# A change to a kernel

A Trainium2 kernel in raw Bass. Each change is traced through the code before it is run; then its result is given, and at the end why.

## The inputs

From the reference program:

~~~python
kernel_name = 'mk_xattn_ffn_d1_seqx_r4_0ca18f'
~~~

The reference program's inputs, by name, type and shape:

~~~text
x: float32 [16, 128, 1024]
ctx_4096: float32 [16, 128, 1024]
L0_xattn_Wq: float32 [512, 128]
L0_xattn_Wk: float32 [512, 128]
L0_xattn_Wv: float32 [512, 128]
L0_xattn_Wo: float32 [128, 512]
L0_xattn_bo: float32 [128]
L0_xattn_g: float32 [1, 128, 1]
L0_ffn_Wq: float32 [64, 1024]
L0_ffn_Wr: float32 [48, 64]
L0_ffn_aux_keys: float32 [256, 64]
L0_ffn_aux_values: float32 [256, 1024]
L0_ffn_Wvd: float32 [64, 1024]
L0_ffn_Wvu: float32 [1024, 64]
L0_ffn_Wu1: float32 [256, 1024]
L0_ffn_bu1: float32 [256]
L0_ffn_Wu2: float32 [1, 256]
L0_ffn_bu2: float32 [1]
L0_ffn_gate_w1: float32 []
L0_ffn_gate_bias: float32 []
L0_ffn_log_rel: float32 [256]
~~~

## The kernel

This version passes the check below. Parts that the changes do not touch are left out, as marked.

~~~python
import concourse.bass as bass
from concourse import mybir
from contextlib import ExitStack
F32 = mybir.dt.float32
F32R = mybir.dt.float32r
ALU = mybir.AluOpType
ACT = mybir.ActivationFunctionType
AX = mybir.AxisListType.X
P = 128
B = 16
C = 128
N = 1024
H, DH = 8, 64
HD = H * DH
T = HD // P
J = N // P
HALF = N // 2
PAIR = 2 * H
EARLY = 8
YB = 4
BY_VECTOR = 2
BLK = 32
QUAD = P // BLK
MOVED = 16 * QUAD * QUAD
LN_EPS = 1e-5
NORM_FLOOR = 1e-24
BOT, RDIM, NSLOT, TOPK, VB = 64, 48, 256, 8, 64
UH = N // 4
UQ = UH + BOT
NEG = -3.0e38
TAU_LOW, TAU_HIGH, EARLY_EXIT = 0.5, 2.0, 0.05
def wait(engine, sem, value):
    if value > 0:
        engine.wait_ge(sem, value)
def place(h):
    return (h % 2) * (H // 2) + h // 2
def attention_ffn_kernel(nc, x, ctx_rows, ctx_cols, WqT_raw, WkT_raw, Wv_rows, WoT_rows, bo_row, g_col, Wuq_cols,
# ... lines 38 to 40 left out
    with ctx:
        def sb(name, shape, dt=F32, scope=ctx):
            return scope.enter_context(nc.sbuf_tensor(name, shape, dt))
        def sem(name):
            return ctx.enter_context(nc.semaphore(name))
        X = sb("x_all", [P, B, N])
        ident = sb("ident", [P, P])
        ones = sb("ones", [P, P])
        half_neg = sb("half_neg", [P, B])
        mv2 = sb("mv2", [P, B, 2])
        rstd2 = sb("rstd2", [P, B, 1])
        nb2 = sb("nb2", [P, B, 1])
        VV = sb("VV", [P, NSLOT // P, P])
        scoreB = sb("scoreB", [P, 2 * NSLOT])
# ... lines 55 to 59 left out
        bo_bc = sb("bo_bc", [P, C])
        g_in = sb("g_in", [P, 1])
        gs = sb("gs", [P, 1])
# ... lines 63 to 65 left out
        nkm = sb("nkm", [P, T])
# ... lines 67 to 80 left out
        ctx_in = sb("ctx_in", [P, N], scope=att)
        ctx_hi = sb("ctx_hi", [P, 2, N], F32R, att)
        ctx_lo = sb("ctx_lo", [P, 2, N], F32R, att)
        WkT = [sb(f"WkT{s}", [P, HD], F32R, att) for s in ("_hi", "_lo")]
        ek = sb("ek", [P, 2, N], scope=att)
# ... lines 86 to 88 left out
        WqT = [sb(f"WqT{s}", [P, HD], F32R, att) for s in ("_hi", "_lo")]
# ... lines 90 to 92 left out
        U = sb("U", [P, H, C], scope=att)
# ... lines 94 to 96 left out
        WqT_in, WkT_in = stage[:, 0:HD], stage[:, HD:2 * HD]
        Wv_in = stage[:, 2 * HD:3 * HD].rearrange("p (t c) -> p t c", t=T)
        WoT_in = stage[:, 3 * HD:4 * HD].rearrange("p (t c) -> p t c", t=T)
        stage2 = X[:, B - 4:, :].rearrange("p b n -> p (b n)")
        valuesT = stage2[:, 0:2 * N].rearrange("p (j s) -> p j s", j=J)
        WvdT = stage2[:, 2 * N:2 * N + HD].rearrange("p (j d) -> p j d", j=J)
        keysT = stage2[0:BOT, 2 * N + HD:2 * N + HD + NSLOT]
        WrT = stage2[0:BOT, 3 * N:3 * N + RDIM]
        Wr_in = stage2[0:RDIM, 3 * N + 64:3 * N + 64 + BOT]
        rkT = stage2[0:RDIM, 3 * N + 256:3 * N + 256 + NSLOT]
        ffn = ExitStack()
        Wuq_in = sb("Wuq_in", [P, J, UQ], scope=ffn)
        WuqT = [sb(f"WuqT{s}", [P, J, UQ], F32R, ffn) for s in ("_hi", "_lo")]
        q_rows = sb("q_rows", [P, B, P], scope=ffn)
        hbuf = sb("hbuf", [P, 2, N], scope=ffn)
        bu1 = sb("bu1", [P, UH], scope=ffn)
        hT = [sb(f"hT{s}", [P, 2, J, C], F32R, ffn) for s in ("_hi", "_lo")]
        Wu2 = sb("Wu2", [P, UH], scope=ffn)
        units = sb("units", [P, 2, UH], scope=ffn)
# ... lines 116 to 122 stand in the diff
        half3 = sb("half3", [P, 3], scope=ffn)
        varh = sb("varh", [P, B], scope=ffn)
        logv = sb("logv", [P, B], scope=ffn)
        logsum = sb("logsum", [P, 1], scope=ffn)
        logmean = sb("logmean", [P, 1], scope=ffn)
        logrec = sb("logrec", [P, 1], scope=ffn)
        normv = sb("normv", [P, B], scope=ffn)
# ... lines 130 to 140 left out
        zT = sb("zT", [P, 2, C], F32R, ffn)
# ... lines 142 to 144 left out
        ffn.close()
# ... lines 146 to 148 left out
        q_slot = ps("q_slot", [P, N])
        k_slot = ps("k_slot", [P, N])
        turn = ps("turn", [P, N])
# ... lines 152 to 157 stand in the diff
            return 4 * (b - B - 1) + i
        small = [gm[:, :], ob[:, :]]
        w_psum = turn[:, 0:NSLOT]
# ... lines 161 to 170 stand in the diff
        x_in = [sem(f"x_in{k}") for k in range(2)]
        ctx_loaded = sem("ctx_loaded")
        ctxT_in = [sem(f"ctxT_in{k}") for k in range(2)]
        wuq_in = sem("wuq_in")
        ffn_in = sem("ffn_in")
        wvu_in = sem("wvu_in")
        out_stored = [sem(f"out_stored{k}") for k in range(YB)]
        consts = sem("consts")
        k_weights = sem("k_weights")
        q_weights = sem("q_weights")
        gs_done = sem("gs_done")
        u_prod = sem("u_prod")
        u_done = sem("u_done")
        vv_prod = sem("vv_prod")
        vv_copied = sem("vv_copied")
        rk_prod = sem("rk_prod")
        rk_copied = sem("rk_copied")
        b1_prod = sem("b1_prod")
        score_ready = sem("score_ready")
        score_zeros = sem("score_zeros")
# ... lines 191 to 198 left out
        ctx_hi_done = sem("ctx_hi_done")
        ctx_lo_done = sem("ctx_lo_done")
        k_prod = sem("k_prod")
        k_max = sem("k_max")
        k_exp = sem("k_exp")
        k_T = sem("k_T")
        k_moved = [sem(f"k_moved{k}") for k in range(2)]
# ... lines 206 to 222 left out
        bo_halved = sem("bo_halved")
# ... lines 224 to 235 left out
        wuq_hi = sem("wuq_hi")
        wuq_lo = sem("wuq_lo")
        query_ones = sem("query_ones")
        half3_done = sem("half3_done")
        varh_step = sem("varh_step")
# ... lines 241 to 252 left out
        rows_T = sem("rows_T")
        query_done = sem("query_done")
# ... lines 255 to 261 left out
        scores = sem("scores")
# ... lines 263 to 265 left out
        logits_ready = sem("logits_ready")
# ... lines 267 to 272 left out
        wvu_hi = sem("wvu_hi")
# ... lines 274 to 281 left out
        PERIODS = B + 3
        TABLES, FFN_DMAS = 5, 5
        def has(b):
            return 0 <= b < B
        @block.sync
        def _(sp):
# ... lines 288 to 296 left out
            def move_k(b, half):
                sp.wait_ge(k_T, 4 * b + 2 * half + 2)
                wait(sp, g_prod, 2 * (b - 1) + half + 1)
                for q in range(QUAD):
                    for a in range(QUAD):
                        sp.dma_start(ekT[q * BLK:(q + 1) * BLK, 2 * half:2 * half + 2, a, :],
                                     kt[a * BLK:(a + 1) * BLK, 2 * half:2 * half + 2,
                                        q * J * BLK:(q + 1) * J * BLK]).then_inc(k_moved[half], 16)
# ... lines 305 to 328 stand in the diff
                move_k(b, 0)
                if b >= 2:
# ... lines 331 to 334 left out
            for half in range(2):
# ... lines 336 to 355 left out
            for k in range(YB):
                sp.wait_ge(out_stored[k], 16 * (B // YB + (k >= YB - BY_VECTOR)))
        @block.tensor
        def _(pe):
            def product(dst, lhs, rhs):
                nc.tensor.matmul(dst, lhs[0], rhs[0], start=True, stop=False)
                nc.tensor.matmul(dst, lhs[1], rhs[0], start=False, stop=False)
# ... lines 363 to 372 stand in the diff
                pe.wait_ge(x_split, b + 1)
                wait(pe, q_sub, 4 * b + i)
                for n in range(2):
                    rows = slice((2 * i + n) * P, (2 * i + n + 1) * P)
                    last = product(q_slot[:, n * HALF:(n + 1) * HALF],
                                   [xn_hi[:, b % 2, rows], xn_lo[:, b % 2, rows]], [w[:, :] for w in WqT])
                last.then_inc(q_prod, 1)
            def q_turn(b, i):
                pe.wait_ge(q_mul, 4 * b + i + 1)
                for t in range(T):
                    for n in range(2):
                        last = nc.tensor.transpose(turn[:, (2 * t + n) * P:(2 * t + n + 1) * P],
                                                   qs_sb[:, i % 2, n * HALF + t * P:n * HALF + (t + 1) * P],
                                                   ident[:, :])
                last.then_inc(q_T, 1)
            def g_part(b, half, js):
                if js[0] == 0:
# ... lines 390 to 397 stand in the diff
                    last = nc.tensor.matmul(gm[:, cols], ctxT[:, b % 2, j, :], ekT[:, 2 * half:2 * half + 2, :, j * BLK:(j + 1) * BLK],
                                            start=(j == 0), stop=(j == J - 1))
                if js[-1] == J - 1:
                    last.then_inc(g_prod, 1)
            def m_product(b):
                pe.wait_ge(g_copied, b + 1)
                for h in range(H):
                    r = DH * (h % 2)
                    last = nc.tensor.matmul(gm[r:r + DH, (h // 2) * C:(h // 2 + 1) * C],
                                            g_sb[:, h * DH:(h + 1) * DH], U[:, place(h), :], start=True, stop=True)
                last.then_inc(m_prod, 1)
            def o_pair(b, i):
                pe.wait_ge(q_copied, 4 * b + i + 1)
# ... lines 411 to 417 stand in the diff
                    for t in range(T):
                        last = nc.tensor.matmul(ob[:, (j % 4) * C:(j % 4 + 1) * C],
                                                q_hd[:, t, j * P:(j + 1) * P], mt_sb[:, b % 2, t, :],
                                                start=(t == 0), stop=(t == T - 1))
                last.then_inc(o_prod, 1)
            def o_turn(b):
                pe.wait_ge(o_scaled, b + 1)
                for j in range(J):
                    last = nc.tensor.transpose(turn[:, j * P:(j + 1) * P], o_sb[:, b % 2, j, :], ident[:, :])
                last.then_inc(o_T, 1)
            def head_products():
# ... lines 429 to 435 stand in the diff
                pe.wait_ge(table_in, 16 * TABLES)
                for s in range(NSLOT // P):
                    for j in range(J):
# ... lines 439 to 448 stand in the diff
                wait(pe, hT_lo_done, b - 1)
                for j in range(J):
                    last = nc.tensor.transpose(slot[k][:, j * P:(j + 1) * P], hbuf[:, k, j * P:(j + 1) * P],
                                               ident[:, :])
                last.then_inc(h_T, 1)
            def hidden_products(b, k):
# ... lines 455 to 460 left out
                for j in range(J):
                    for n, (a, c) in enumerate(((0, 0), (1, 0), (0, 1))):
                        last = nc.tensor.matmul(dst[:, 0:UQ], hT[a][:, k, j, :], WuqT[c][:, j, :],
                                                start=(j == 0 and n == 0), stop=(j == J - 1 and n == 2))
                last.then_inc(units_prod, 1)
# ... lines 466 to 472 stand in the diff
                nc.tensor.matmul(score_psum(b), query[:, b, :], scoreB[:, :], start=True, stop=True).then_inc(scores, 1)
            def hidden_step(b):
                if b == EARLY + 5:
                    pe.wait_ge(logsum_done, 1)
                    pe.wait_ge(query_done, 2 * (b - EARLY - 1))
# ... lines 478 to 482 left out
                if b < B:
                    if b == 0:
                        pe.wait_ge(mt_copied, 2 * B)
                        pe.wait_ge(wuq_hi, 1)
# ... lines 487 to 493 stand in the diff
                        pe.wait_ge(o_copied, 2 * B)
# ... lines 495 to 507 stand in the diff
            def take_turn(user, b, i=0):
                if used:
# ... lines 510 to 516 stand in the diff
                for i in range(4):
# ... lines 518 to 538 stand in the diff
                        take_turn(o_turn, e)
# ... lines 540 to 550 stand in the diff
                        h_transpose(0, 0)
                    if early_step(b, i) >= 0:
                        hidden_step(early_step(b, i))
            for b in range(EARLY, B + 1):
                hidden_step(b)
# ... lines 556 to 562 left out
            def z_product(b, k):
                pe.wait_ge(wT_copied, b + 1)
                wait(pe, z_split, b)
                for s in range(NSLOT // P):
                    last = nc.tensor.matmul(z_psum, VV[:, s, :], wT[:, k, s, :], start=(s == 0),
                                            stop=(s == NSLOT // P - 1))
                last.then_inc(z_prod, 1)
            def f_product(b, k):
# ... lines 571 to 573 left out
                wait(pe, f_scaled, b - 1)
# ... lines 575 to 582 stand in the diff
            pe.wait_ge(query_done, B)
# ... lines 584 to 591 stand in the diff
                    w_transpose(i - 1, (i - 1) % 2)
# ... lines 593 to 595 left out
        def _(act):
# ... lines 597 to 600 left out
            def x_layernorm(b):
                act.wait_ge(x_rstd, b + 1)
                act.wait_ge(x_nb, b + 1)
                wait(act, x_split, b)
                wait(act, l2_sum, b - 2)
                nc.scalar.activation(xn[:, :], X[:, b, :], ACT.Identity, bias=nb[:, :],
                                     scale=rstd[:, :]).then_inc(x_norm, 1)
            def x_high(b):
                act.wait_ge(x_norm, b + 1)
                wait(act, q_prod, 4 * (b - 1))
                nc.scalar.copy(xn_hi[:, b % 2, :], xn[:, :]).then_inc(x_hi, 1)
            def k_exponential(b, i):
# ... lines 613 to 619 stand in the diff
                wait(act, m_prod, b)
                nc.scalar.copy(g_sb[:, :], gm[:, :]).then_inc(g_copied, 1)
            def q_exponential(b, i):
                act.wait_ge(q_sub, 4 * b + i + 1)
                nc.scalar.activation(qs_sb[:, i % 2, :], qs_sb[:, i % 2, :], ACT.Exp).then_inc(q_exp, 1)
# ... lines 625 to 652 left out
            def unit_sum(b, k):
                act.wait_ge(gelu_weighted, b + 1)
                nc.scalar.activation(units[:, k, :], units[:, k, :], ACT.Identity,
                                     accum_out=learned[:, b, :]).then_inc(learned_done, 1)
            def hidden_step(b):
# ... lines 658 to 663 left out
                if has(b - 1):
# ... lines 665 to 676 stand in the diff
                act.wait_ge(come, 16)
# ... lines 678 to 683 stand in the diff
                    if i == 0 and has(e):
# ... lines 685 to 687 left out
                    qb, qi = (p, i - 1) if i else (o, 3)
                    if has(qb):
                        q_exponential(qb, qi)
# ... lines 691 to 693 left out
                        ctx_high(b + 1)
# ... lines 695 to 713 stand in the diff
                    if b == B and i == 3:
                        for half in range(2):
                            act.wait_ge(k_moved[half], MOVED * B)
                        h_scale(0, 0)
                        h_scale(1, 1)
                    if early_step(b, i) >= 0:
                        hidden_step(early_step(b, i))
# ... lines 721 to 735 left out
            def f_scale(b, k):
# ... lines 737 to 739 left out
                nc.scalar.mul(y_out[:, b % YB, :], slot[k][:, :], oscale[:, b, :]).then_inc(f_scaled, 1)
            for i in range(1, B + 2 + BY_VECTOR):
# ... lines 742 to 747 stand in the diff
                                         scale=0.5).then_inc(gate_tanh, 1)
                if i == 2:
                    act.wait_ge(gate_arg, 1)
                    nc.scalar.activation(gb[:, :], ga[:, :], ACT.Tanh, bias=half3[:, 2:3],
                                         scale=half3[:, 1:2]).then_inc(gate_tanh, 1)
# ... lines 753 to 759 left out
        def _(pool):
            def ctx_low(b):
                pool.wait_ge(ctx_hi_done, b + 1)
                nc.gpsimd.tensor_tensor(ctx_lo[:, b % 2, :], ctx_in[:, :], ctx_hi[:, b % 2, :].bitcast(F32),
                                        ALU.subtract).then_inc(ctx_lo_done, 1)
            def rstd_pow(b):
                pool.wait_ge(x_mv, b + 1)
                wait(pool, x_norm, b)
                wait(pool, x_nb, b)
                nc.gpsimd.tensor_scalar(ve[:, :], mv1[:, 1:2], LN_EPS, None, ALU.add).then_inc(x_ve, 1)
                pool.wait_ge(x_ve, b + 1)
                nc.gpsimd.tensor_tensor(rstd[:, :], ve[:, :], half_neg[:, 0:1], ALU.pow).then_inc(x_rstd, 1)
            def x_low(b):
                pool.wait_ge(x_hi, b + 1)
                nc.gpsimd.tensor_tensor(xn_lo[:, b % 2, :], xn[:, :], xn_hi[:, b % 2, :].bitcast(F32),
                                        ALU.subtract).then_inc(x_split, 1)
# ... lines 776 to 788 left out
            def rstd2_pow(b):
# ... lines 790 to 792 left out
                nc.gpsimd.tensor_tensor(rstd2[:, b, :], ve2[:, :], half_neg[:, 0:1], ALU.pow).then_inc(rstd2_done, 1)
# ... lines 794 to 797 left out
            nc.gpsimd.memset(ones[:, :], 1.0).then_inc(consts, 1)
# ... lines 799 to 820 stand in the diff
                            pool.wait_ge(k_moved[half], MOVED * B)
                        nc.gpsimd.memset(q_rows[:, :, BOT:P], 1.0).then_inc(query_ones, 1)
                    if early_step(b, i) >= 0:
                        hidden_sum(early_step(b, i))
            rstd2_pow(B - 1)
            for b in range(EARLY, B):
# ... lines 827 to 833 stand in the diff
                pool.wait_ge(y_done, b + 1)
# ... lines 835 to 837 left out
        def _(dve):
            V = nc.vector
            def x_statistics(b):
                dve.wait_ge(x_in[b % 2], 16 * (b // 2 + 1))
                for s in range(2):
                    V.bn_stats(st1[:, 6 * s:6 * s + 6], X[:, b, s * HALF:(s + 1) * HALF]).then_inc(x_stats, 1)
                dve.wait_ge(x_stats, 2 * (b + 1))
                wait(dve, x_nb, b)
                wait(dve, x_rstd, b)
                V.bn_aggr(mv1[:, :], st1[:, :]).then_inc(x_mv, 1)
            def x_bias(b):
                dve.wait_ge(x_rstd, b + 1)
                wait(dve, x_norm, b)
                V.scalar_tensor_tensor(nb[:, :], mv1[:, 0:1], -1.0, rstd[:, :], ALU.mult,
# ... lines 852 to 858 stand in the diff
                V.transpose(kt[:, i, :], ek[:, i % 2, :]).then_inc(k_T, 1)
            def k_scale(b):
                dve.wait_ge(k_exp, 4 * (b + 1))
                V.reciprocal(krec[:, :], ksum[:, b % 2, :]).then_inc(krec_done, 1)
                dve.wait_ge(krec_done, b + 1)
                wait(dve, mt_copied, 2 * b)
                V.tensor_scalar_mul(kscale[:, :], krec[:, :], float(DH) ** -0.5).then_inc(kscale_done, 1)
            def mt_scale(b):
                dve.wait_ge(m_prod, b + 1)
                dve.wait_ge(kscale_done, b + 1)
                dve.wait_ge(bo_halved, 1)
                wait(dve, o_prod, 4 * (b - 1))
                V.scalar_tensor_tensor(mt_sb[:, b % 2, 0, :], gm[:, 0:C], kscale[:, 0:1], bo_bc[:, :], ALU.mult,
                                       ALU.add).then_inc(mt_copied, 1)
                V.tensor_tensor(mt_sb[:, b % 2, 1:T, :], gm[:, C:].rearrange("p (t c) -> p t c", c=C),
                                kscale[:, 1:T].unsqueeze(2).broadcast_to([P, T - 1, C]),
                                ALU.mult).then_inc(mt_copied, 1)
# ... lines 876 to 885 left out
            def q_reciprocal(b, i):
                n = 4 * b + i
                dve.wait_ge(q_exp, n + 1)
                wait(dve, q_rec, n)
                V.tensor_reduce(qsum[:, :], qs_sb[:, i % 2, :].rearrange("p (m d) -> p m d", d=DH), AX,
                                ALU.add).then_inc(q_sum, 1)
                dve.wait_ge(q_sum, n + 1)
                wait(dve, q_mul, n - 1)
                V.reciprocal(qrec[:, i % 2, :], qsum[:, :]).then_inc(q_rec, 1)
            def norm_sum(b):
                dve.wait_ge(o_squared, b + 1)
                wait(dve, rn_pow, b)
                V.tensor_reduce(l2[:, :], sq_sb, AX, ALU.add).then_inc(l2_sum, 1)
            def residual(b):
                dve.wait_ge(o_T, b + 1)
                V.scalar_tensor_tensor(X[:, b, :], turn[:, :], gs[:, :], X[:, b, :], ALU.mult,
                                       ALU.add).then_inc(x1_done, 1)
            def statistics(b):
                dve.wait_ge(x1_done, b + 1)
                wait(dve, mv2_done, b)
                for s in range(2):
                    V.bn_stats(st2[:, 6 * s:6 * s + 6], X[:, b, s * HALF:(s + 1) * HALF]).then_inc(stats2, 1)
                dve.wait_ge(stats2, 2 * (b + 1))
                V.bn_aggr(mv2[:, b, :], st2[:, :]).then_inc(mv2_done, 1)
            def scale_bias(b):
                dve.wait_ge(rstd2_done, b + 1)
                dve.wait_ge(mv2_done, b + 1)
                V.scalar_tensor_tensor(nb2[:, b, :], mv2[:, b, 0:1], -1.0, rstd2[:, b, :], ALU.mult,
                                       ALU.mult).then_inc(nb2_done, 1)
            def hT_low(b, k):
                dve.wait_ge(hT_hi_done, b + 1)
                wait(dve, units_prod, b - 1)
                V.tensor_tensor(hT[1][:, k, :, :], slot[k][:, :].rearrange("p (j c) -> p j c", j=J),
                                hT[0][:, k, :, :].bitcast(F32), ALU.subtract).then_inc(hT_lo_done, 1)
            def unit_bias(b, k):
                dve.wait_ge(units_prod, b + 1)
                wait(dve, learned_done, b - 1)
                V.tensor_tensor(units[:, k, :], unit_psum(b)[:, 0:UH], bu1[:, :], ALU.add).then_inc(units_biased, 1)
            def query_rows(b):
# ... lines 925 to 1016 stand in the diff
                dve.wait_ge(normv_step, 1)
                V.reciprocal(logrec[:, :], logmean[:, :]).then_inc(normv_step, 1)
                dve.wait_ge(normv_step, 2)
                V.tensor_scalar(varh[:, :], logv[:, :], logrec[:, :], 0.5, ALU.mult, ALU.mult).then_inc(normv_step, 1)
                dve.wait_ge(normv_step, 3)
                V.tensor_scalar_add(normv[:, :], varh[:, :], 1.25).then_inc(normv_step, 1)
# ... lines 1023 to 1065 left out
            def finish(b, k):
# ... lines 1067 to 1069 left out
                wait(dve, out_stored[b % YB], 16 * (b // YB))
                for half in range(2):
# ... lines 1072 to 1088 stand in the diff
                if i == 2:
                    gate_value()
# ... lines 1091 to 1118 left out
        "Wvd_cols": tiles(a["L0_ffn_Wvd"].T),
        "values_cols": tiles(a["L0_ffn_aux_values"].T),
# ... lines 1121 to 1144 left out
~~~

## The check

Each version is built for the chip and then run in the instruction-level simulator with its race detector on. The run must end, and the outputs must be finite and agree with the reference within bounds. A version can fail by a data race, a semaphore race, a deadlock, NaN or inf, wrong values, a read of memory that it has not written, or a refusal by the build. The simulator fills memory that was never written with NaN and refuses most reads of bytes that still belong to an earlier tile. The race detector takes semaphore waits and drains, with what follows from them, as order. Queue order serves between TensorE's matmuls and transposes, except in the row-tile case below; on another engine it does not order a compute instruction's write after an earlier compute instruction's read, whatever the distance. It also counts as data races, when nothing orders them, two engines on one PSUM bank and 32-partition quadrant, reads included; two matmuls from different row tiles of one tiling mode into one bank and quadrant; and two Pool instructions in which different Q7 cores both read or both write the same 16 partitions, the cores being counted from each operand's start partition. A wait on an engine's compute instruction covers its earlier compute instructions. Most reads of SBUF or PSUM bytes last written under another tensor's name are refused, padding included.

## Change 1, to the kernel above

~~~diff
--- before.py
+++ after.py
@@ -116,7 +116,7 @@
         query = sb("query", [P, B, C], scope=ffn)
         WvuT_in = sb("WvuT_in", [P, N], scope=ffn)
         WvuT_hi = sb("WvuT_hi", [P, N], F32R, ffn)
-        WvuT_lo = sb("WvuT_lo", [VB, N], F32R, ffn)
+        WvuT_lo = sb("WvuT_lo", [P, N], F32R, ffn)
         bu2 = sb("bu2", [P, 1], scope=ffn)
         gate_w = sb("gate_w", [P, 1], scope=ffn)
         gate_b = sb("gate_b", [P, 1], scope=ffn)
@@ -152,6 +152,8 @@
         gm = ps("gm", [P, HALF])
         ob = ps("ob", [P, HALF])
         slot = [k_slot, q_slot]
+        def k_psum(b, i):
+            return q_slot if b == 0 and i % 2 else k_slot
         def unit_psum(b):
             return gm if b < EARLY else turn[:, b % 2 * HALF:(b % 2 + 1) * HALF]
         def early_step(b, i):
@@ -161,10 +163,17 @@
         z_psum = turn[:, HALF:HALF + C]
         def score_psum(b):
             return k_slot[:, b * HALF:(b + 1) * HALF] if b < 2 else small[b % 2]
+        def query_psum(b):
+            return q_slot[:, b % 2 * HALF:b % 2 * HALF + P] if b >= B - 2 else small[b % 2][:, 0:P]
+        def queries(b):
+            if b == B:
+                return range(B - 2, B)
+            return range(2 * (b - EARLY - 1), 2 * (b - EARLY))
         logtotal_psum = gm[:, HALF - 1:HALF]
         k_weights_in = sem("k_weights_in")
         q_weights_in = sem("q_weights_in")
         head_weights_in = sem("head_weights_in")
+        ident_in = sem("ident_in")
         side_in = sem("side_in")
         table_in = sem("table_in")
         log_rel_in = sem("log_rel_in")
@@ -305,24 +314,16 @@
             sp.dma_start(WkT_in, WkT_raw).then_inc(k_weights_in, 16)
             load_ctx(0)
             load_x(0)
-            sp.dma_start(ident[:, :], identity).then_inc(side_in, 16)
             sp.dma_start(WqT_in, WqT_raw).then_inc(q_weights_in, 16)
             sp.dma_start(Wv_in, Wv_rows).then_inc(head_weights_in, 16)
             sp.dma_start(WoT_in, WoT_rows).then_inc(head_weights_in, 16)
-            sp.dma_start(bo_bc[:, :], bo_row.broadcast_to([P, C])).then_inc(side_in, 16)
-            sp.dma_start(g_in[:, :], g_col).then_inc(side_in, 16)
             load_ctxT(0)
             load_ctx(1)
             load_x(1)
-            sp.dma_start(valuesT, values_cols).then_inc(table_in, 16)
-            sp.dma_start(WvdT, Wvd_cols).then_inc(table_in, 16)
-            sp.dma_start(keysT, keysT_raw).then_inc(table_in, 16)
-            sp.dma_start(WrT, WrT_raw).then_inc(table_in, 16)
-            sp.dma_start(Wr_in, Wr_raw).then_inc(table_in, 16)
+            sp.dma_start(ident[:, :], identity).then_inc(ident_in, 16)
+            sp.dma_start(bo_bc[:, :], bo_row.broadcast_to([P, C])).then_inc(side_in, 16)
+            sp.dma_start(g_in[:, :], g_col).then_inc(side_in, 16)
             load_ctxT(1)
-            sp.wait_ge(score_zeros, 1)
-            for n in range(2):
-                sp.dma_start(scoreB[BOT:BOT + 1, n * NSLOT:(n + 1) * NSLOT], log_rel_row).then_inc(log_rel_in, 16)
             for b in range(B):
                 if 2 <= b + 1 < B:
                     load_x(b + 1)
@@ -363,10 +364,10 @@
                 return nc.tensor.matmul(dst, lhs[0], rhs[1], start=False, stop=True)
             def k_tile(b, i):
                 pe.wait_ge(ctx_lo_done, b + 1)
-                wait(pe, k_exp, 4 * b + i)
+                wait(pe, k_exp, 4 * b + i - (b == 0))
                 for n in range(2):
                     cols = slice(n * HALF, (n + 1) * HALF)
-                    last = product(k_slot[:, cols], [w[:, i * P:(i + 1) * P] for w in WkT],
+                    last = product(k_psum(b, i)[:, cols], [w[:, i * P:(i + 1) * P] for w in WkT],
                                    [ctx_hi[:, b % 2, cols], ctx_lo[:, b % 2, cols]])
                 last.then_inc(k_prod, 1)
             def q_pair(b, i):
@@ -390,8 +391,6 @@
                     pe.wait_ge(k_moved[half], MOVED * (b + 1))
                     if half == 0:
                         pe.wait_ge(ctxT_in[b % 2], 16 * (b // 2 + 1))
-                        if b == 0:
-                            pe.wait_ge(score_ready, 2)
                         wait(pe, mt_copied, 2 * b)
                 cols = slice(half * 2 * P, (half + 1) * 2 * P)
                 for j in js:
@@ -411,7 +410,7 @@
                 if i == 0:
                     pe.wait_ge(mt_copied, 2 * (b + 1))
                     if b == 0:
-                        pe.wait_ge(vv_copied, 1)
+                        pe.wait_ge(score_ready, 2)
                 if i % 2 == 0:
                     wait(pe, o_copied, 2 * b + i // 2)
                 for j in (2 * i, 2 * i + 1):
@@ -429,7 +428,7 @@
                 pe.wait_ge(head_weights_in, 16 * 2)
                 for h in range(H):
                     r = DH * (h % 2)
-                    last = nc.tensor.matmul(q_slot[:, place(h) * C:(place(h) + 1) * C], Wv_in[r:r + DH, h // 2, :],
+                    last = nc.tensor.matmul(turn[:, place(h) * C:(place(h) + 1) * C], Wv_in[r:r + DH, h // 2, :],
                                             WoT_in[r:r + DH, h // 2, :], start=True, stop=True)
                 last.then_inc(u_prod, 1)
             def value_products():
@@ -439,10 +438,11 @@
                         last = nc.tensor.matmul(ob[:, s * VB:(s + 1) * VB], valuesT[:, j, s * P:(s + 1) * P],
                                                 WvdT[:, j, :], start=(j == 0), stop=(j == J - 1))
                 last.then_inc(vv_prod, 1)
-                nc.tensor.matmul(gm[0:RDIM, 0:NSLOT], WrT, keysT, start=True, stop=True).then_inc(rk_prod, 1)
+                nc.tensor.matmul(ob[0:RDIM, NSLOT:2 * NSLOT], WrT, keysT, start=True, stop=True).then_inc(rk_prod, 1)
             def score_product():
+                pe.wait_ge(vv_copied, 1)
                 pe.wait_ge(rk_copied, 1)
-                nc.tensor.matmul(gm[0:BOT, 0:NSLOT], Wr_in, rkT, start=True, stop=True).then_inc(b1_prod, 1)
+                nc.tensor.matmul(ob[0:BOT, 0:NSLOT], Wr_in, rkT, start=True, stop=True).then_inc(b1_prod, 1)
             def h_transpose(b, k):
                 pe.wait_ge(h_done, b + 1)
                 wait(pe, hT_hi_done, b - 1)
@@ -466,7 +466,7 @@
             def query_transpose(b, k):
                 pe.wait_ge(rows_copied, max(b, EARLY - 1) + 1)
                 wait(pe, query_done, b - 1)
-                nc.tensor.transpose(small[k][:, 0:P], q_rows[:, b, :], ident[:, :]).then_inc(rows_T, 1)
+                nc.tensor.transpose(query_psum(b), q_rows[:, b, :], ident[:, :]).then_inc(rows_T, 1)
             def score(b):
                 pe.wait_ge(query_done, b + 1)
                 wait(pe, logits_ready, b - 1)
@@ -487,7 +487,8 @@
                         pe.wait_ge(wuq_lo, 1)
                     if b == EARLY:
                         pe.wait_ge(x1_done, B)
-                    hidden_products(b, b % 2)
+                    if b < B - 1:
+                        hidden_products(b, b % 2)
                 if b > EARLY:
                     if b == EARLY + 1:
                         pe.wait_ge(units_biased, EARLY)
@@ -495,13 +496,15 @@
                         pe.wait_ge(query_ones, 1)
                     if b == EARLY + 5:
                         pe.wait_ge(normv_step, 1)
-                    for n in (2 * (b - EARLY - 1), 2 * (b - EARLY - 1) + 1):
+                    for n in queries(b):
                         query_transpose(n, n % 2)
+                if b == B - 2:
+                    pe.wait_ge(log_rel_in, 16 * 2)
+                    for n in range(2):
+                        score(n)
                 if b == B - 1:
-                    pe.wait_ge(log_rel_in, 16 * 2)
-                    pe.wait_ge(score_ready, 2)
-                    pe.wait_ge(vv_copied, 1)
-                    for n in range(2):
+                    hidden_products(b, b % 2)
+                    for n in range(2, 4):
                         score(n)
             copies = {q_turn: (q_copied, 4), o_turn: (x1_done, 1)}
             used = []
@@ -510,7 +513,6 @@
                     before, n = used.pop()
                     pe.wait_ge(copies[before][0], n)
                 used.append((user, copies[user][1] * b + i + 1))
-            pe.wait_ge(side_in, 16 * 3)
             pe.wait_ge(k_weights, 2)
             for b in range(PERIODS):
                 p, o, e = b - 1, b - 2, b - 3
@@ -518,21 +520,28 @@
                     if has(b):
                         k_tile(b, i)
                     if has(p):
-                        if i == 0:
+                        if i == 0 and p > 0:
                             g_part(p, 0, range(0, 4))
-                        if i == 1:
+                        if i == 1 and p > 0:
                             g_part(p, 0, range(4, 8))
-                        if i == 2:
+                        if i == 2 and p > 0:
                             g_part(p, 1, range(0, 8))
                     qb, qi = (p, i - 2) if i >= 2 else (o, i + 2)
                     if has(qb):
+                        if qb == 0 and qi == 0:
+                            pe.wait_ge(u_done, 1)
+                            pe.wait_ge(ident_in, 16)
                         take_turn(q_turn, qb, qi)
                         q_turn(qb, qi)
                     if has(p):
                         if p == 0 and i == 0:
-                            pe.wait_ge(u_done, 1)
                             pe.wait_ge(q_weights, 2)
+                            pe.wait_ge(k_exp, 4)
                         q_pair(p, i)
+                        if p == 0 and i == 1:
+                            g_part(p, 0, range(0, 8))
+                        if p == 0 and i == 3:
+                            g_part(p, 1, range(0, 8))
                         if i == 3:
                             m_product(p)
                     if has(e) and i == 2:
@@ -540,11 +549,11 @@
                         o_turn(e)
                     if has(o):
                         o_pair(o, i)
-                    if b == 0 and i == 0:
+                    if b == 0 and i == 3:
                         head_products()
-                    if b == 0 and i == 2:
+                    if b == 1 and i == 2:
                         value_products()
-                    if b == 0 and i == 3:
+                    if b == 1 and i == 3:
                         score_product()
                     if b == B and i == 3:
                         pe.wait_ge(k_exp, 4 * B)
@@ -575,8 +584,7 @@
                 for n in range(2):
                     cols = slice(n * HALF, (n + 1) * HALF)
                     nc.tensor.matmul(slot[k][:, cols], zT[:, k, :], WvuT_hi[:, cols], start=True, stop=False)
-                    last = nc.tensor.matmul(slot[k][:, cols], zT[0:VB, k, :], WvuT_lo[:, cols], start=False,
-                                            stop=True)
+                    last = nc.tensor.matmul(slot[k][:, cols], zT[:, k, :], WvuT_lo[:, cols], start=False, stop=True)
                 last.then_inc(f_prod, 1)
             pe.wait_ge(units_biased, B)
             pe.wait_ge(rows_copied, B)
@@ -584,8 +592,8 @@
             pe.wait_ge(wvu_hi, 1)
             pe.wait_ge(wvu_lo, 1)
             for i in range(1, B + 3):
-                if 2 <= i < B:
-                    score(i)
+                if 4 <= i + 1 < B:
+                    score(i + 1)
                 if has(i - 2):
                     z_product(i - 2, i % 2)
                 if has(i - 1):
@@ -613,7 +621,7 @@
                 act.wait_ge(k_max, 4 * b + i + 1)
                 wait(act, k_T, 4 * b + i - 1)
                 wait(act, krec_done, b - 1)
-                nc.scalar.activation(ek[:, i % 2, :], k_slot[:, :], ACT.Exp, bias=nkm[:, i:i + 1],
+                nc.scalar.activation(ek[:, i % 2, :], k_psum(b, i)[:, :], ACT.Exp, bias=nkm[:, i:i + 1],
                                      accum_out=ksum[:, b % 2, i:i + 1]).then_inc(k_exp, 1)
             def g_copy(b):
                 act.wait_ge(g_prod, 2 * (b + 1))
@@ -665,12 +673,10 @@
                     unit_gelu(b - 1, (b - 1) % 2)
                 if b + 2 < B:
                     h_scale(b + 2, b % 2)
-                if b == EARLY + 2:
+                if b == EARLY + 3:
                     act.wait_ge(varh_step, 2)
                     nc.scalar.activation(logv[:, :], varh[:, :], ACT.Ln, bias=ones[:, 0:1]).then_inc(logv_done, 1)
-                    act.wait_ge(wvu_in, 16)
-                    nc.scalar.copy(WvuT_hi[:, :], WvuT_in[:, :]).then_inc(wvu_hi, 1)
-                if has(b - 1):
+                if 0 < b < B:
                     unit_sum(b - 1, (b - 1) % 2)
             for weights, raw, come, done in ((WkT, WkT_in, k_weights_in, k_weights),
                                              (WqT, WqT_in, q_weights_in, q_weights)):
@@ -678,6 +684,8 @@
                 nc.scalar.copy(weights[0][:, :], raw).then_inc(done, 1)
                 if weights is WkT:
                     ctx_high(0)
+            x_layernorm(0)
+            x_high(0)
             for b in range(PERIODS):
                 p, o, e = b - 1, b - 2, b - 3
                 for i in range(4):
@@ -695,19 +703,36 @@
                     qb, qi = (p, i - 2) if i >= 2 else (o, i + 2)
                     if has(qb):
                         if qb == 0 and qi == 0:
-                            act.wait_ge(u_done, 1)
                             act.wait_ge(k_weights, 2)
                             act.wait_ge(q_weights, 2)
                         q_copy(qb, qi)
                     if i == 0 and has(e):
                         o_square(e)
-                    if i == 1 and has(b):
+                    if i == 1 and 0 < b < B:
                         x_layernorm(b)
                     if i == 2:
-                        if has(p):
+                        if has(p) and p > 0:
                             g_copy(p)
-                        if has(b):
+                        if 0 < b < B:
                             x_high(b)
+                    if b == 1 and i == 0:
+                        act.wait_ge(u_prod, 1)
+                        nc.scalar.copy(U[:, :, :].rearrange("p h c -> p (h c)"), turn[:, :]).then_inc(u_done, 1)
+                    if b == 1 and i == 3:
+                        g_copy(0)
+                        act.wait_ge(vv_prod, 1)
+                        nc.scalar.copy(VV[:, :, :].rearrange("p s (r d) -> p s r d", d=VB),
+                                       ob[:, 0:2 * VB].rearrange("p (s d) -> p s d", d=VB).unsqueeze(2).broadcast_to(
+                                           [P, NSLOT // P, P // VB, VB])).then_inc(vv_copied, 1)
+                        act.wait_ge(rk_prod, 1)
+                        nc.scalar.copy(rkT, ob[0:RDIM, NSLOT:2 * NSLOT]).then_inc(rk_copied, 1)
+                        act.wait_ge(score_zeros, 1)
+                        nc.scalar.mul(scoreB[0:BOT, NSLOT:2 * NSLOT], keysT,
+                                      float(BOT) ** -0.5).then_inc(score_ready, 1)
+                    if b == 2 and i == 0:
+                        act.wait_ge(b1_prod, 1)
+                        nc.scalar.mul(scoreB[0:BOT, 0:NSLOT], ob[0:BOT, 0:NSLOT],
+                                      float(RDIM) ** -0.5).then_inc(score_ready, 1)
                     if b == B and i == 2:
                         act.wait_ge(wuq_in, 16)
                         nc.scalar.copy(WuqT[0][:, :, :], Wuq_in[:, :, :]).then_inc(wuq_hi, 1)
@@ -742,6 +767,7 @@
                 if has(i - 1):
                     softmax_exp(i - 1, (i - 1) % 2)
                 if i == 1:
+                    unit_sum(B - 1, (B - 1) % 2)
                     act.wait_ge(learned_done, B)
                     act.wait_ge(half3_done, 1)
                     nc.scalar.activation(ga[:, :], learned[:, :, 0], ACT.Tanh, bias=half3[:, 0:1],
@@ -799,22 +825,31 @@
             pool.wait_ge(consts, 2)
             nc.gpsimd.memset(scoreB[BOT:P, :], 0.0).then_inc(score_zeros, 1)
             pool.wait_ge(score_zeros, 1)
-            ctx_low(0)
+            rstd_pow(0)
+            x_low(0)
+            ctx_low(1)
+            nc.gpsimd.dma_start(valuesT, values_cols).then_inc(table_in, 16)
+            nc.gpsimd.dma_start(WvdT, Wvd_cols).then_inc(table_in, 16)
+            nc.gpsimd.dma_start(keysT, keysT_raw).then_inc(table_in, 16)
+            nc.gpsimd.dma_start(WrT, WrT_raw).then_inc(table_in, 16)
+            nc.gpsimd.dma_start(Wr_in, Wr_raw).then_inc(table_in, 16)
+            for n in range(2):
+                nc.gpsimd.dma_start(scoreB[BOT:BOT + 1, n * NSLOT:(n + 1) * NSLOT], log_rel_row).then_inc(log_rel_in, 16)
             for b in range(PERIODS):
                 p, o, e = b - 1, b - 2, b - 3
                 for i in range(4):
                     qb, qi = (p, i - 1) if i else (o, 3)
                     if has(qb):
                         q_scale(qb, qi)
-                    if i == 0 and has(b):
+                    if i == 0 and 0 < b < B:
                         rstd_pow(b)
                     if i == 0 and has(e - 1):
                         rstd2_pow(e - 1)
-                    if i == 1 and has(b + 1):
+                    if i == 1 and b > 0 and has(b + 1):
                         ctx_low(b + 1)
                     if i == 1 and has(e):
                         norm_scale(e)
-                    if i == 3 and has(b):
+                    if i == 3 and 0 < b < B:
                         x_low(b)
                     if b == B and i == 3:
                         for half in range(2):
@@ -827,7 +862,7 @@
                 hidden_sum(b)
                 if b == EARLY + 2:
                     pool.wait_ge(wvu_hi, 1)
-                    nc.gpsimd.tensor_tensor(WvuT_lo[:, :], WvuT_in[0:VB, :], WvuT_hi[0:VB, :].bitcast(F32),
+                    nc.gpsimd.tensor_tensor(WvuT_lo[:, :], WvuT_in[:, :], WvuT_hi[:, :].bitcast(F32),
                                             ALU.subtract).then_inc(wvu_lo, 1)
             for b in range(B - BY_VECTOR):
                 pool.wait_ge(f_scaled, b + 1)
@@ -852,7 +887,7 @@
                                        ALU.mult).then_inc(x_nb, 1)
             def k_maximum(b, i):
                 dve.wait_ge(k_prod, 4 * b + i + 1)
-                V.tensor_reduce(nkm[:, i:i + 1], k_slot[:, :], AX, ALU.max, negate=True).then_inc(k_max, 1)
+                V.tensor_reduce(nkm[:, i:i + 1], k_psum(b, i)[:, :], AX, ALU.max, negate=True).then_inc(k_max, 1)
             def k_turn(b, i):
                 dve.wait_ge(k_exp, 4 * b + i + 1)
                 wait(dve, k_moved[i // 2], MOVED * b)
@@ -925,92 +960,10 @@
                 V.tensor_copy(q_rows[:, b, 0:BOT], unit_psum(b)[:, UH:UQ]).then_inc(rows_copied, 1)
             def query_copy(b, k):
                 dve.wait_ge(rows_T, b + 1)
-                V.tensor_copy(query[:, b, :], small[k][:, 0:P]).then_inc(query_done, 1)
+                V.tensor_copy(query[:, b, :], query_psum(b)).then_inc(query_done, 1)
             def unit_weights(b, k):
                 dve.wait_ge(gelu_done, b + 1)
                 V.tensor_tensor(units[:, k, :], units[:, k, :], Wu2[:, :], ALU.mult).then_inc(gelu_weighted, 1)
-            def hidden_step(b):
-                if b == 0:
-                    dve.wait_ge(ffn_in, 16 * FFN_DMAS)
-                    for half in range(2):
-                        dve.wait_ge(k_moved[half], MOVED * B)
-                    hT_low(0, 0)
-                if b + 1 < B:
-                    hT_low(b + 1, (b + 1) % 2)
-                if has(b - 1):
-                    unit_weights(b - 1, (b - 1) % 2)
-                if b < B:
-                    unit_bias(b, b % 2)
-                    query_rows(b)
-                if b > EARLY:
-                    for n in (2 * (b - EARLY - 1), 2 * (b - EARLY - 1) + 1):
-                        query_copy(n, n % 2)
-            for weights, raw, done in ((WkT, WkT_in, k_weights), (WqT, WqT_in, q_weights)):
-                dve.wait_ge(done, 1)
-                V.tensor_tensor(weights[1][:, :], raw, weights[0][:, :].bitcast(F32), ALU.subtract).then_inc(done, 1)
-            for b in range(PERIODS):
-                p, o, e = b - 1, b - 2, b - 3
-                for i in range(4):
-                    kb, ki = (b, i - 1) if i else (p, 3)
-                    if has(kb):
-                        k_turn(kb, ki)
-                    if has(b):
-                        k_maximum(b, i)
-                    qb, qi = (p, i - 1) if i else (o, 3)
-                    if has(qb):
-                        q_reciprocal(qb, qi)
-                    if i == 0 and has(b):
-                        x_statistics(b)
-                    if i == 1:
-                        if has(p):
-                            k_scale(p)
-                        if has(e):
-                            norm_sum(e)
-                        if has(b):
-                            x_bias(b)
-                        if has(e - 1):
-                            scale_bias(e - 1)
-                    if has(p):
-                        q_shift(p, i)
-                    if i == 2 and has(e):
-                        residual(e)
-                    if i == 3 and has(e):
-                        statistics(e)
-                    if i == 3 and has(p):
-                        mt_scale(p)
-                    if b == 0 and i == 0:
-                        dve.wait_ge(side_in, 16 * 3)
-                        V.tensor_scalar_mul(bo_bc[:, :], bo_bc[:, :], 0.5).then_inc(bo_halved, 1)
-                        V.tensor_scalar_mul(gs[:, :], g_in[:, :], float(C) ** 0.5).then_inc(gs_done, 1)
-                        dve.wait_ge(gs_done, 1)
-                        dve.wait_ge(u_prod, 1)
-                        V.tensor_copy(U[:, :, :].rearrange("p h c -> p (h c)"), q_slot[:, :]).then_inc(u_done, 1)
-                    if b == 0 and i == 2:
-                        dve.wait_ge(vv_prod, 1)
-                        V.tensor_copy(VV[:, :, :].rearrange("p s (r d) -> p s r d", d=VB),
-                                      ob[:, 0:2 * VB].rearrange("p (s d) -> p s d", d=VB).unsqueeze(2).broadcast_to(
-                                          [P, NSLOT // P, P // VB, VB])).then_inc(vv_copied, 1)
-                        dve.wait_ge(rk_prod, 1)
-                        V.tensor_copy(rkT, gm[0:RDIM, 0:NSLOT]).then_inc(rk_copied, 1)
-                        V.tensor_scalar_mul(scoreB[0:BOT, NSLOT:2 * NSLOT], keysT,
-                                            float(BOT) ** -0.5).then_inc(score_ready, 1)
-                    if b == 0 and i == 3:
-                        dve.wait_ge(b1_prod, 1)
-                        V.tensor_scalar_mul(scoreB[0:BOT, 0:NSLOT], gm[0:BOT, 0:NSLOT],
-                                            float(RDIM) ** -0.5).then_inc(score_ready, 1)
-                    if b == B and i == 3:
-                        dve.wait_ge(wuq_hi, 1)
-                        V.tensor_tensor(WuqT[1][:, :, :], Wuq_in[:, :, :], WuqT[0][:, :, :].bitcast(F32),
-                                        ALU.subtract).then_inc(wuq_lo, 1)
-                    if early_step(b, i) >= 0:
-                        hidden_step(early_step(b, i))
-            scale_bias(B - 1)
-            for n, src in enumerate((bu2, gate_w, gate_b)):
-                last = V.tensor_scalar_mul(half3[:, n:n + 1], src[:, :], 0.5)
-            last.then_inc(half3_done, 1)
-            V.tensor_tensor(varh[:, :], mv2[:, :, 1], rstd2[:, :, 0], ALU.mult).then_inc(varh_step, 1)
-            dve.wait_ge(varh_step, 1)
-            V.tensor_tensor(varh[:, :], varh[:, :], rstd2[:, :, 0], ALU.mult).then_inc(varh_step, 1)
             def log_mean():
                 dve.wait_ge(logtotal, 1)
                 V.tensor_scalar(logmean[:, :], logtotal_psum, 1.0 / (B * C), 1e-6, ALU.mult, ALU.add).then_inc(normv_step, 1)
@@ -1072,17 +1025,97 @@
                     cols = slice(half * HALF, (half + 1) * HALF)
                     V.scalar_tensor_tensor(y_out[:, b % YB, cols], slot[k][:, cols], oscale[:, b, :], X[:, b, cols],
                                            ALU.mult, ALU.add).then_inc(y_last, 1)
+            def hidden_step(b):
+                if b == 0:
+                    dve.wait_ge(ffn_in, 16 * FFN_DMAS)
+                    for half in range(2):
+                        dve.wait_ge(k_moved[half], MOVED * B)
+                    hT_low(0, 0)
+                if b + 1 < B:
+                    hT_low(b + 1, (b + 1) % 2)
+                if b == B - 1:
+                    top(0, 0)
+                    for n in queries(b):
+                        query_copy(n, n % 2)
+                if b == B:
+                    top(1, 1)
+                if has(b - 1):
+                    unit_weights(b - 1, (b - 1) % 2)
+                if b < B:
+                    unit_bias(b, b % 2)
+                    query_rows(b)
+                if b > EARLY and b != B - 1:
+                    for n in queries(b):
+                        query_copy(n, n % 2)
+            def weights_low(weights, raw, done):
+                dve.wait_ge(done, 1)
+                V.tensor_tensor(weights[1][:, :], raw, weights[0][:, :].bitcast(F32), ALU.subtract).then_inc(done, 1)
+            weights_low(WkT, WkT_in, k_weights)
+            dve.wait_ge(ctx_hi_done, 1)
+            V.tensor_tensor(ctx_lo[:, 0, :], ctx_in[:, :], ctx_hi[:, 0, :].bitcast(F32),
+                            ALU.subtract).then_inc(ctx_lo_done, 1)
+            x_statistics(0)
+            weights_low(WqT, WqT_in, q_weights)
+            x_bias(0)
+            for b in range(PERIODS):
+                p, o, e = b - 1, b - 2, b - 3
+                for i in range(4):
+                    kb, ki = (b, i - 1) if i else (p, 3)
+                    if has(kb):
+                        k_turn(kb, ki)
+                    if has(b):
+                        k_maximum(b, i)
+                    qb, qi = (p, i - 1) if i else (o, 3)
+                    if has(qb):
+                        q_reciprocal(qb, qi)
+                    if i == 0 and 0 < b < B:
+                        x_statistics(b)
+                    if i == 1:
+                        if has(p):
+                            k_scale(p)
+                        if has(e):
+                            norm_sum(e)
+                        if 0 < b < B:
+                            x_bias(b)
+                        if has(e - 1):
+                            scale_bias(e - 1)
+                    if has(p):
+                        q_shift(p, i)
+                    if i == 2 and has(e):
+                        residual(e)
+                    if i == 3 and has(e):
+                        statistics(e)
+                    if i == 3 and has(p):
+                        mt_scale(p)
+                    if b == 0 and i == 3:
+                        dve.wait_ge(side_in, 16 * 2)
+                        V.tensor_scalar_mul(bo_bc[:, :], bo_bc[:, :], 0.5).then_inc(bo_halved, 1)
+                        V.tensor_scalar_mul(gs[:, :], g_in[:, :], float(C) ** 0.5).then_inc(gs_done, 1)
+                    if b == B and i == 3:
+                        dve.wait_ge(wuq_hi, 1)
+                        V.tensor_tensor(WuqT[1][:, :, :], Wuq_in[:, :, :], WuqT[0][:, :, :].bitcast(F32),
+                                        ALU.subtract).then_inc(wuq_lo, 1)
+                    if early_step(b, i) >= 0:
+                        hidden_step(early_step(b, i))
+            scale_bias(B - 1)
+            for n, src in enumerate((bu2, gate_w, gate_b)):
+                last = V.tensor_scalar_mul(half3[:, n:n + 1], src[:, :], 0.5)
+            last.then_inc(half3_done, 1)
+            V.tensor_tensor(varh[:, :], mv2[:, :, 1], rstd2[:, :, 0], ALU.mult).then_inc(varh_step, 1)
+            dve.wait_ge(varh_step, 1)
+            V.tensor_tensor(varh[:, :], varh[:, :], rstd2[:, :, 0], ALU.mult).then_inc(varh_step, 1)
             for b in range(EARLY, B + 1):
+                if b == EARLY + 1:
+                    dve.wait_ge(wvu_in, 16)
+                    V.tensor_copy(WvuT_hi[:, :], WvuT_in[:, :]).then_inc(wvu_hi, 1)
                 if b == EARLY + 4:
                     dve.wait_ge(logv_done, 1)
                     V.reduce_sum(logsum[:, :], logv[:, :], AX).then_inc(logsum_done, 1)
                 if b == EARLY + 5:
                     log_mean()
-                if b == B:
-                    top(0, 0)
                 hidden_step(b)
             for i in range(1, B + 2):
-                if i < B:
+                if 2 <= i < B:
                     top(i, i % 2)
                 if i == 1:
                     gate_argument()
~~~

### Trace

1. Hunks, in order.
- `WvuT_lo` grows from 64 to 128 partitions.
- `k_psum`, `query_psum`, `queries` and `ident_in` are new. Key tiles 1 and 3 of batch 0 use `q_slot`; queries 14 and 15 use `q_slot`.
- SP drops the table and `log_rel` loads; ident gets its own semaphore.
- `k_tile` waits for one fewer `k_exp` in batch 0. `g_part` loses `score_ready`; `o_pair` gains it.
- `head_products` goes to `turn`; rk and b1 go to `ob`.
- Scores 0 and 1 move to PE step 14, and 2 and 3 to step 15; `hidden_products(15)` follows the query transposes.
- PE runs batch 0's `g_part` later, head products at b=0,i=3, and table products at b=1.
- `f_product` takes K=128 for the low part.
- ACT takes the U, VV, rkT and scoreB copies; `Ln` moves to step 11; `unit_sum(15)` moves to the last loop.
- Pool runs `rstd_pow(0)`, `x_low(0)`, `ctx_low(1)` and the table DMAs before its loop.
- DVE takes `ctx_lo` of batch 0 and `WvuT_hi`, and places `top(0,0)` in step 15 and `top(1,1)` in step 16.

2. `k_psum`. Tiles 0..3 of batch 0 alternate k_slot, q_slot, k_slot, q_slot, with `k_exp` waits of 0, 0, 1, 2. Tile 2 rewrites k_slot after exp 0, and that exp followed `k_max` 1, so both readers are done. Tile (1,0) waits for 4. `q_pair(0,0)` writes q_slot after `pe.wait_ge(k_exp, 4)`. Closed.

3. Start-up. DVE needs `k_weights` 1 and `ctx_hi_done` 1, both made by ACT before `x_layernorm(0)`. Then `x_statistics(0)` gives x_mv, Pool gives x_rstd, DVE `x_bias(0)` gives x_nb, and ACT normalises. `weights_low(WqT)` needs `q_weights` 1, which ACT increments before the layernorm. There is no cycle. Pool's `ctx_low(1)` waits for `ctx_hi_done` 2, which ACT makes in period 0 without needing later Pool work in the printed lines. `ctx_lo_done` is raised by DVE before Pool, because Pool's `rstd_pow(0)`, ahead of `ctx_low(1)`, waits for x_mv 1, which DVE makes after its `ctx_lo` write; whether `ctx_in` is reloaded too early depends on `load_ctx`, which is left out. `ctx_in` is a single buffer, but nothing further can be derived from that here.

4. U. Even h go to `turn` bank 0 and odd h to bank 1 through `place(h)`, so the row tiles at 0 and 64 stay in separate banks. ACT copies after `u_prod` 1. `q_turn(0,0)` overwrites turn after `u_done` 1 and reads ident after `ident_in` 16. `m_product(0)` comes later. Closed.

5. Does rk, now in `ob`, meet ACT's VV read of the same bank? `vv_prod` is incremented before the rk matmul, so that wait alone would not suffice. ACT first runs `g_copy(0)`, with `g_prod` 2, raised by `g_part(0,1)` at PE b=1,i=3, after rk at i=2. A wait on an engine's compute instruction covers its earlier compute instructions. b1 then waits for vv_copied and rk_copied. `o_pair(0,0)` waits for `score_ready` 2, made by ACT at b=2,i=0 after `q_copy(0,2)`, whose transpose precedes that `o_pair` on PE. No cycle and no collision.

6. gm in batch 0. Its first writer is now `g_part(0,0)` and the old tenant has moved out, so the removed wait has nothing left to guard. `move_k(1,0)` needs `g_prod` 1, made at PE b=1,i=1. DVE `k_turn(1,0)` needs only batch 0's moves. PE i=3 is g_part, m_product (g_copied 1), then score_product; ACT i=3 is g_copy, VV, rkT, the same order. Closed.

7. Tables. keysT is read by ACT after rk_prod, and PE had waited for `table_in` 80. The scoreB row-64 DMA follows `score_zeros` on Pool, and ACT's writes touch partitions 0..63 after the same wait. gs loses its `gs_done` wait, but `krec_done` in `k_scale(0)` is raised by a later DVE instruction and waited on long before `residual(0)`. Closed.

8. WvuT. DVE writes hi at step 9, Pool reads all 128 partitions at step 10, and PE waits for both. The K=128 low product reads all of zT, which the hi product already read. `Ln` at step 11 precedes DVE's `logv_done` wait at step 12. `unit_sum(15)` waits for gelu_weighted 16, made at DVE step 16. Closed.

9. PE step 14: `hidden_products(14)`, queries 10 and 11, then score(0) and score(1) into k_slot. The last transpose in k_slot is batch 14. Its split copies feed `hidden_products(14)`, whose waits are in left-out lines but must cover hT. Queries 14 and 15 use q_slot at step 16, after batch 15's products. Closed to that extent.

10. PE step 15: `queries(15)` = 12, 13. `query_psum(12)` = gm[:, 0:128] and `query_psum(13)` = ob[:, 0:128]. Next come `hidden_products(15)` into turn, score(2) and score(3). `score_psum(2)` = small[0] = gm, and score(2) writes all 512 columns. Is DVE's copy of query 12 out of gm finished by then? Score(2) waits for `query_done` 3 and, by `wait(pe, logits_ready, b - 1)`, for `logits_ready` 1. Copy 12 raises query_done to 13. The transposes waited only for `query_done` 11 and 12.

11. Can `logits_ready` 1 cover the copy? DVE step 15 is `top(0, 0)`, then `query_copy(12)` and `query_copy(13)`, then unit_weights(14), unit_bias(15) and query_rows(15). The body of `top` is left out; by name and use its first call brings logits_ready to 1, and that call stands before copy 12. So the wait orders only what precedes the copy. `hidden_products(15)` needs hT_low(15), made in DVE step 14, and a turn half released by batch 13. Neither lies after copy 12. Its wait lines are left out, but its data call for nothing later.

12. Score(3) in ob waits for `logits_ready` 2, from `top(1, 1)` in DVE step 16, after copy 13. That one is ordered. Before the change, every score from 2 on stood after `pe.wait_ge(query_done, B)`, which covered gm. The early placement leaves that wait behind. DVE step 16 needs units_prod 16, issued before score(2), so the score waits form no deadlock.

13. Consequence: TensorE writes gm, all quadrants, while VectorE may still read gm[:, 0:128] for query 12. That is a same-byte write after an unordered read, and also a PSUM bank access by two engines. The Trainium skill's PSUM page says such accesses must be guarded by bank and quadrant. Step 5's collision is covered; this one has no covering wait in the printed lines.

14. Ranking: start-up, U, tables and the weights close. The exposed access is score(2) into gm against `query_copy(12)`. The race detector is expected to report it even where the values would come out right. What remains uncertain is the unseen `top` and the waits of `hidden_products`. The forecast is a data race.

Verdict before the run: it fails with a data race (chance of passing: 24 in 100).

### Result

The version failed with a data race.

~~~text
PsumBankConflict: PSUM bank conflict (core 0): PE WRITE(gm) and the earlier DVE READ(gm) both use PSUM bank 6, partitions 0-31, and nothing orders them: the earlier instruction is DVE instruction #703 and engine PE is only synchronized with DVE instructions through #702.
Prior Instruction I-8362 : DVE TensorCopy wait:S[rows_T]>=13 out=[dt.float32@query_set+1536:[[2048, 128], [1, 128]]] in=[dt.float32@gm_set:[[512, 128], [1, 128]]]  update:S[query_done]++1
Current Instruction I-4399 :  PE Matmult wait:S[logits_ready]>=1 out=[dt.float32@gm_set:[[512, 128], [1, 512]]] in=[dt.float32@scoreB_set:[[512, 128], [1, 512]], dt.float32@query_set+256:[[2048, 128], [1, 128]]] start_tensor_calc=True stop_tensor_calc=True tile_size=(128, 128) tile_position=(0, 0)  update:S[scores]++1
~~~

## Trying a fix

Steps 10 and 11 found it. The PE Matmult waiting for `logits_ready` 1 is score(2) into `gm`; DVE #703 is `query_copy(12)`, waiting for `rows_T` 13. PE's knowledge ends at #702, so score(2) must also wait for copy 12. Waiting for `query_done` 14 covers copy 13 in `ob` too.

~~~diff
--- before.py
+++ after.py
@@ -505,4 +505,5 @@
                 if b == B - 1:
                     hidden_products(b, b % 2)
+                    pe.wait_ge(query_done, B - 2)
                     for n in range(2, 4):
                         score(n)
~~~

Copies 12 and 13 raise `query_done` to 13 and 14, so a wait for `B - 2` puts both reads before scores 2 and 3. Their transposes are issued earlier on PE, and DVE makes both copies before it needs units 15, so no cycle appears. What remains is a fault hidden behind this one, in the unprinted `top`, `f_product` waits or the final loops; the printed order shows none, which makes a pass likely. Chance of passing: 82 in 100.

The patched version passed the check.

The run confirms that the added wait removes the reported conflict and that no other fault follows in this check; the patched version was not run on a chip. It cures the fault. The wait for 14 orders slightly more than `score(2)` needs, since 13 covers copy 12: that score can no longer overlap `query_copy(13)`. The early scores stay where the change put them.

## Why change 1 failed

The rule is in the Trainium skill's PSUM page: two engines on one bank and quadrant need an order. Before the change, scores 2 and up stood after `pe.wait_ge(query_done, B)`, which covered the bank. A chip is exposed too: that page says it raises `PSUM_COLLISION` and spoils colliding reads, and the score could overwrite query 12. No chip run is shown.

The trace in hindsight. The forecast was right. Steps 10 and 11 decided it, by setting the score's wait against a copy that stands after `top(0, 0)`.

Step 11 rested on the left-out body of `top`, and the message bears its reading out. Steps 3 and 9 left doubts about `load_ctx` and the waits of `hidden_products`. The patched version passed with only the added wait, so neither fails this check. Step 12's claim that `score(3)` is ordered by `logits_ready` 2 was not tested alone, as the wait for 14 covers copy 13 as well.

To carry over. When a matmul is moved ahead of a broad wait, list the last earlier access, read or write, by each other engine to its PSUM bank and quadrants. Then check that a remaining wait orders the matmul after each, directly or through another engine, by the increment of a compute instruction or a drain at or after that access in the accessing engine's own program order.
